# Modulated selective-scan layer with feed-forward and a 160-expert mixture, row by row

A Trainium2 kernel in raw Bass, and a series of changes to it. Each change is traced through the code, then its result is given.

The kernel pushes each row of 512 positions through a modulated selective-scan mixer, a feed-forward part and a top-8 router, and sends it through 80 pairs of routed experts plus one shared block. All engines run at once: while `row_stages(row + 1, ...)` carries the next row through the mixer, the 81 expert blocks of the current row are slotted in at named points and inside the scan loop. In the scan the tensor engine broadcasts B and C rows into PSUM, the scalar engine forms decay factors, the vector engine forms `dbx` and runs the scan, and GPSIMD multiplies by C and adds into `y`. Expert weights stream through a ten-slot ring, and `up_bank`, `comb_bank` and `e_v` alternate between two buffers. Explicit semaphores carry the ordering between engines, and `Signal.by` turns a row and a count within it into the value to wait for.

## The inputs

The reference program's inputs, by name, type and shape:

~~~text
L0_attn_hidden_states: float32 [8, 512, 128]
L0_attn_in_proj_w: float32 [128, 512]
L0_attn_conv_w: float32 [256, 4]
L0_attn_conv_b: float32 [256]
L0_attn_x_proj_w: float32 [256, 96]
L0_attn_dt_proj_w: float32 [64, 256]
L0_attn_dt_proj_b: float32 [256]
L0_attn_dt_ln_w: float32 [64]
L0_attn_b_ln_w: float32 [16]
L0_attn_c_ln_w: float32 [16]
L0_attn_A_log: float32 [256, 16]
L0_attn_D_skip: float32 [256]
L0_attn_out_proj_w: float32 [256, 128]
L0_attn_input_ln_w: float32 [128]
L0_attn_pre_moe_ln_w: float32 [128]
L0_attn_gate_w: float32 [128, 512]
L0_attn_up_w: float32 [128, 512]
L0_attn_down_w: float32 [512, 128]
L0_ffn_router_w: float32 [160, 128]
L0_ffn_expert_bias: float32 [160]
L0_ffn_w_gate: float32 [160, 64, 128]
L0_ffn_w_down: float32 [160, 128, 64]
L0_ffn_w_gate_shared: float32 [64, 128]
L0_ffn_w_down_shared: float32 [128, 64]
L0_c: float32 [8, 128]
L0_wmod: float32 [128, 768]
~~~

## The kernel

This version passes the check below. Parts that the changes do not touch are left out, as marked.

~~~python
from contextlib import ExitStack
import concourse.bass as bass
from concourse import mybir
ALU = mybir.AluOpType
ACT = mybir.ActivationFunctionType
BF16 = mybir.dt.bfloat16
F32 = mybir.dt.float32
AX_X = mybir.AxisListType.X
P = 128
DM = 128
DI = 256
HALVES = DI // P
NS = 16
RANK = 64
TAPS = 4
FF = 512
FB = FF // P
EXPERTS = 160
TOPK = 8
INTER = 64
SCALE = 2.5
PROJ = RANK + 2 * NS
SEQ = 512
TILES = SEQ // P
EPS_LN = 1e-5
EPS_RMS = 1e-6
PAIRS = EXPERTS // 2
GROUPS = EXPERTS // 32
GP = 16
RING = 10
HRING = 5
BLOCKS = PAIRS + 1
LAG = 2
LOOP_PAIRS = 8
BEFORE = 3
STATES_PER_TURN = 4
TURNS = NS // STATES_PER_TURN
PER_TURN = LOOP_PAIRS * GROUPS // TURNS
FIRST_LOOP = BEFORE * GROUPS
FIRST_AFTER = FIRST_LOOP + LOOP_PAIRS * GROUPS
TURN_SHARE = [0, 3, 5, 8, 10]
FFN_BANKS = [(0, 2), (1, 0), (2, 1), (0, 2)]
assert PER_TURN == RING and RING % 2 == 0 and RING % HRING == 0 and FIRST_LOOP % HRING == 0
A_POINTS = {f"a{i + 1}": i for i in range(FIRST_LOOP)}
C_POINTS = {f"c{i + 1}": FIRST_AFTER + i for i in range(BLOCKS - FIRST_AFTER)}
POINTS = {**A_POINTS, **C_POINTS}
class Block:
    def __init__(self, q, slot, pair, lap):
        self.q, self.slot, self.pair, self.lap = q, slot, pair, lap
        self.group, self.h_slot, self.two = slot % GROUPS, slot % HRING, slot % 2
    def before(self, n):
        return Block(self.q - n, (self.slot - n) % RING, None, None)
def block_at(q):
    return Block(q, q % RING, q // GROUPS if q < PAIRS else None, q // RING)
def block_in_turn(turn, k):
    at = FIRST_LOOP + k
    return Block(PER_TURN * turn + at, at % RING, PER_TURN // GROUPS * turn + at // GROUPS, turn + at // RING)
def block_in_lap(lap, k):
    return Block(RING * lap + k, k, RING // GROUPS * lap + k // GROUPS, lap)
class Signal:
    def __init__(self, sem, per_row, credit):
        self.sem, self.per_row, self.credit = sem, per_row, credit
    def by(self, row, k=None):
        return row * self.per_row + (self.per_row if k is None else k) + self.credit
def build(nc, A, out, rows):
    with ExitStack() as ctx:
        def sb(name, shape, dt=F32):
            return ctx.enter_context(nc.sbuf_tensor(name, shape, dt))
        def bank(name, dt=F32):
            return ctx.enter_context(nc.psum_tensor(name, [P, 2048 // (4 if dt == F32 else 2)], dt))
        def sig(name, per_row=1, credit=0):
            return Signal(ctx.enter_context(nc.semaphore(name)), per_row, credit)
# ... lines 73 to 100 left out
        CONV_B, DT_B, D_HALF, IN_LN, PRE_LN, DT_LN = 0, 2, 4, 6, 7, 8
# ... lines 102 to 126 left out
        dtn_tm = sb("dtn_tm", [P, TILES, RANK])
        bcn = sb("bcn", [P, TILES, 2 * NS])
        bcs = sb("bcs", [P, TILES, 2 * NS])
        bc_rem = sb("bc_rem", [P, TILES, 2 * NS])
        bc_parts = sb("bc_parts", [P, TILES, 3, 2 * NS], BF16)
        dtn_cm = sb("dtn_cm", [RANK, SEQ])
        bc_cm = sb("bc_cm", [96, SEQ], BF16)
        dt_min = conv
        dt_exp = conv_th
        dt_ln = z_th
        dt = [sb(f"dt{h}", [P, SEQ]) for h in range(HALVES)]
        dtx = [sb(f"dtx{h}", [P, SEQ]) for h in range(HALVES)]
        c_sb = sb("c_sb", [P, SEQ])
        dbx = [sb(f"dbx{h}", [P, SEQ]) for h in range(HALVES)]
        state = [[sb(f"state{i}{h}", [P, SEQ]) for h in range(HALVES)] for i in range(2)]
        read = [sb(f"read{h}", [P, SEQ]) for h in range(HALVES)]
        y = [sb(f"y{h}", [P, SEQ]) for h in range(HALVES)]
        yz = [sb(f"yz{h}", [P, SEQ]) for h in range(HALVES)]
        hid_tm = sb("hid_tm", [P, TILES, DM])
        ss2 = sb("ss2", [P, TILES])
        ms2 = sb("ms2", [P, TILES])
        r2 = sb("r2", [P, TILES])
        f_th, f_v, f_act = read, dbx, dt + dtx
        att_tm = sb("att_tm", [P, TILES, DM])
        gat_tm = sb("gat_tm", [P, TILES, DM])
# ... lines 152 to 186 left out
        M = [bank("m0"), bank("m1"), bank("m2")]
# ... lines 188 to 235 left out
        mod_dram = nc.dram_tensor("mod_rows", (rows, 6 * DM), F32, kind="Internal").ap()
        x_dram = A["x"].rearrange("b (t p) d -> b p t d", p=P)
        out_dram = out.rearrange("b (t p) d -> b p t d", p=P)
        def tiles_of(ap, row):
            return ap[bass.ds(row, 1)].rearrange("o p t d -> p (o t) d")
        LOADS = [
# ... lines 242 to 256 left out
        N_LOADS = [16 * sum(q == k for q, _, _ in LOADS) for k in range(3)]
        N_PREP = 11
        block = ctx.enter_context(nc.Block())
        @block.sync
        def _(sp):
# ... lines 262 to 264 left out
            for k in range(RING):
                sp.dma_start(w_ring[:, k, :, :], A["experts"][k]).then_inc(w_in[k].sem, 16)
            def refill(row, turn, source):
                for k in range(RING):
                    sp.wait_ge(e_down.sem, e_down.by(row, RING * turn + k + 1))
                    sp.dma_start(w_ring[:, k, :, :], A["experts"][bass.ds(source + k, 1)]
                                 .rearrange("o p a n -> p (o a) n")).then_inc(w_in[k].sem, 16)
# ... lines 272 to 278 left out
        def _(pool):
            for q, dst, src in LOADS:
                if q == 2:
                    pool.dma_start(dst, src).then_inc(c_loaded[2].sem, 16)
            nc.gpsimd.memset(ident[:, :], 0.0).then_inc(ident_zero.sem, 1)
            nc.gpsimd.memset(identb[:, :], 0.0).then_inc(ident_zero.sem, 1)
            nc.gpsimd.memset(pair_sel[:, :, :], 0.0).then_inc(ident_zero.sem, 1)
            nc.gpsimd.memset(row_sel[:, :, :], 0.0).then_inc(ident_zero.sem, 1)
            nc.gpsimd.memset(neg_half[:, :], -0.5).then_inc(ident_zero.sem, 1)
            for i, s in enumerate((read_done, scan_done, dbx_done, c_copied, eo_done, o_out)):
                nc.gpsimd.memset(raised[:, i:i + 1], 0.0).then_inc(s.sem, s.credit)
            pool.wait_ge(ident_zero.sem, 5)
            for t in (ident, identb):
# ... lines 292 to 303 left out
            def spread(slot):
                return mod[:, slot:slot + 1, :].to_broadcast([P, TILES, DM])
            def root(dst, src, n):
                return nc.gpsimd.tensor_tensor(dst, src, neg_half[:, 0:n], ALU.pow)
            def row_stages(m):
                pool.wait_ge(ln1_var.sem, ln1_var.by(m))
                root(rstd1[:, :], var1[:, :], TILES).then_inc(ln1_rs.sem, 1)
                pool.wait_ge(xn_done.sem, xn_done.by(m))
                pool.wait_ge(mod_in.sem, mod_in.by(m))
                nc.gpsimd.tensor_tensor(hs_tm[:, :, :], xn_tm[:, :, :], spread(SC1), ALU.mult).then_inc(hs_done.sem, 1)
                pool.wait_ge(hs_done.sem, hs_done.by(m))
                nc.gpsimd.tensor_tensor(h_tm[:, :, :], hs_tm[:, :, :], spread(SH1), ALU.add).then_inc(h_done.sem, 1)
                pool.wait_ge(ms1_done.sem, ms1_done.by(m))
                root(r1[:, :], ms1[:, :], TILES).then_inc(r1_done.sem, 1)
                pool.wait_ge(ms3_done.sem, ms3_done.by(m))
                root(r3[:, :, :].rearrange("p t k -> p (t k)"), ms3[:, :, :].rearrange("p t k -> p (t k)"), 3 * TILES)\
                    .then_inc(r3_done.sem, 1)
                for h in range(HALVES):
                    pool.wait_ge(y0_done.sem, y0_done.by(m, h + 1))
                    pool.wait_ge(dt_done.sem, dt_done.by(m, h + 1))
                    nc.gpsimd.tensor_tensor(dtx[h][:, :], dt[h][:, :], x2[h][:, :], ALU.mult).then_inc(dtx_done.sem, 1)
                with pool.Fori(0, TURNS) as turn:
                    for s in range(STATES_PER_TURN):
                        for h in range(HALVES):
                            k = STATES_PER_TURN * HALVES * turn + HALVES * s + h
                            pool.wait_ge(scan_done.sem, scan_done.by(m, k + 1))
                            if h == 0:
                                pool.wait_ge(c_copied.sem, c_copied.by(m, STATES_PER_TURN * turn + s + 1))
                            nc.gpsimd.tensor_tensor(read[h][:, :], state[s % 2][h][:, :], c_sb[:, :], ALU.mult)\
                                .then_inc(read_done.sem, 1)
                            pool.wait_ge(read_done.sem, read_done.by(m, k + 1))
                            nc.gpsimd.tensor_tensor(y[h][:, :], y[h][:, :], read[h][:, :], ALU.add)\
                                .then_inc(y_done.sem, 1)
                for h in range(HALVES):
                    pool.wait_ge(y_done.sem, y_done.by(m, 2 * NS - 1 + h))
                    nc.gpsimd.tensor_tensor(yz[h][:, :], y[h][:, :], z2[h][:, :], ALU.mult).then_inc(yz_done.sem, 1)
                pool.wait_ge(ms2_done.sem, ms2_done.by(m))
                root(r2[:, :], ms2[:, :], TILES).then_inc(r2_done.sem, 1)
                pool.wait_ge(att_done.sem, att_done.by(m))
                nc.gpsimd.tensor_tensor(gat_tm[:, :, :], att_tm[:, :, :], spread(G1), ALU.mult).then_inc(gat_done.sem, 1)
                pool.wait_ge(gat_done.sem, gat_done.by(m))
                nc.gpsimd.tensor_tensor(x1_tm[:, :, :], gat_tm[:, :, :], x_tm[:, :, :], ALU.add).then_inc(x1_done.sem, 1)
                pool.wait_ge(ln2_var.sem, ln2_var.by(m))
                root(rstd2[:, :], var2[:, :], TILES).then_inc(ln2_rs.sem, 1)
                pool.wait_ge(xn2_done.sem, xn2_done.by(m))
                nc.gpsimd.tensor_tensor(hs2_tm[:, :, :], xn2_tm[:, :, :], spread(SC2), ALU.mult).then_inc(hs2_done.sem, 1)
                pool.wait_ge(hs2_done.sem, hs2_done.by(m))
                nc.gpsimd.tensor_tensor(h2_tm[:, :, :], hs2_tm[:, :, :], spread(SH2), ALU.add).then_inc(h2_done.sem, 1)
            row_stages(0)
            with pool.Fori(0, rows - 1) as row:
                row_stages(row + 1)
        @block.tensor
        def _(pe):
            def transposed(dst, src, width, idn):
                for t in range(TILES):
                    last = nc.tensor.transpose(dst[0:width, t * P:(t + 1) * P], src(t), idn[:, :])
                return last
            def up(row, e, steady):
                shared = e.pair is None
                if steady:
                    pe.wait_ge(e_vd.sem, e_vd.by(row, e.q - 1))
                if shared:
                    nc.tensor.matmul(up_bank[e.two][0:INTER, :], shared_up[:, :], h2_live[:, :], start=True,
                                     stop=True).then_inc(e_up.sem, 1)
                    return
                pe.wait_ge(w_in[e.slot].sem, w_in[e.slot].by(row, 16 * (e.lap + 1)))
                nc.tensor.matmul(up_bank[e.two][:, :], w_ring[:, e.slot, 0, :], h2_live[:, :], start=True,
                                 stop=True).then_inc(e_up.sem, 1)
                if steady:
                    pe.wait_ge(e_hd.sem, e_hd.by(row, e.q - 1))
                nc.tensor.matmul(comb_bank[e.two][:, :], pair_sel[:, e.pair, :] if isinstance(e.pair, int) else
                                 pair_sel[:, bass.ds(e.pair, 1), :].rearrange("p o n -> p (o n)"),
                                 comb_live[:, e.group, :], start=True, stop=True).then_inc(e_c.sem, 1)
            def down(row, e, first=False, shared=False):
                pe.wait_ge(e_hd.sem, e_hd.by(row, e.q + 1))
                if shared:
                    nc.tensor.matmul(acc_bank[:, :], shared_down[:, :], e_h[0:INTER, e.h_slot, :], start=False,
                                     stop=True).then_inc(e_down.sem, 1)
                else:
                    nc.tensor.matmul(acc_bank[:, :], w_ring[:, e.slot, 1, :], e_h[:, e.h_slot, :], start=first,
                                     stop=False).then_inc(e_down.sem, 1)
            def experts(row, q):
                if q == 0:
                    pe.wait_ge(live_h2.sem, live_h2.by(row))
                    pe.wait_ge(live_comb.sem, live_comb.by(row))
                up(row, block_at(q), steady=q >= 2)
                if q == LAG:
                    pe.wait_ge(eo_done.sem, eo_done.by(row, 0))
                if q >= LAG:
                    down(row, block_at(q - LAG), first=q == LAG)
            def finish_experts(row):
                down(row, block_at(PAIRS - 1))
                down(row, block_at(PAIRS), shared=True)
            def turn_out(row):
                pe.wait_ge(eo_done.sem, eo_done.by(row))
                transposed(M[0], lambda t: e_out[:, t * P:(t + 1) * P], P, ident).then_inc(eT_mm.sem, 1)
            def row_stages(m, at, scan_experts):
                for p in ("a1", "a2", "a3", "a4", "a5"):
                    at(p)
                pe.wait_ge(hn_done.sem, hn_done.by(m))
                transposed(M[0], lambda t: hn_tm[:, t, :], P, ident).then_inc(hT_mm.sem, 1)
                at("a6")
                pe.wait_ge(hT_done.sem, hT_done.by(m))
                for h in range(HALVES):
                    nc.tensor.matmul(M[1 + h][:, :], in_w[:, h * P:(h + 1) * P], h_cm[:, :], start=True, stop=True)\
                        .then_inc(in_mm.sem, 1)
                nc.tensor.matmul(M[0][:, :], in_w[:, DI:DI + P], h_cm[:, :], start=True, stop=True)\
                    .then_inc(in_mm.sem, 1)
                at("a7")
                at("a8")
                pe.wait_ge(conv_done.sem, conv_done.by(m, TAPS))
                nc.tensor.matmul(M[1][:, :], in_w[:, DI + P:], h_cm[:, :], start=True, stop=True)\
                    .then_inc(in_mm.sem, 1)
                at("a9")
# ... lines 418 to 433 left out
                for h in range(HALVES):
                    nc.tensor.matmul(M[2 * (1 - h)][:, :], dtproj_w[:, h * P:(h + 1) * P], dtn_cm[:, :], start=True,
                                     stop=True).then_inc(dt_mm.sem, 1)
                at("a15")
                with pe.Fori(0, TURNS) as turn:
                    pe.wait_ge(bcT_done.sem, bcT_done.by(m))
                    pe.wait_ge(dt_done.sem, dt_done.by(m))
                    for s in range(STATES_PER_TURN):
                        n = STATES_PER_TURN * turn + s
                        pe.wait_ge(dbx_done.sem, dbx_done.by(m, HALVES * n))
                        nc.tensor.matmul(b_bank[:, :], row_sel[:, bass.ds(n, 1), :].rearrange("p o n -> p (o n)"),
                                         bc_cm[:, :], start=True, stop=True).then_inc(b_mm.sem, 1)
                        pe.wait_ge(c_copied.sem, c_copied.by(m, n))
                        nc.tensor.matmul(c_bank[:, :], row_sel[:, bass.ds(n + NS, 1), :].rearrange("p o n -> p (o n)"),
                                         bc_cm[:, :], start=True, stop=True).then_inc(cn_mm.sem, 1)
                        for k in range(TURN_SHARE[s], TURN_SHARE[s + 1]):
                            scan_experts(turn, k)
# ... lines 451 to 488 left out
                for t in range(TILES):
                    last = nc.tensor.matmul(M[1 + t // 3][:, t % 3 * EXPERTS:(t % 3 + 1) * EXPERTS],
                                            h2_cm[:, t * P:(t + 1) * P], router_w[:, :], start=True, stop=True)
                last.then_inc(rt_mm.sem, 1)
                for p in ("c20", "c21", "c22", "c23", "c24", "c25", "c26"):
# ... lines 494 to 502 left out
            pe.wait_ge(c_silu.sem, 1)
            nc.tensor.matmul(M[0][0:rows, :], c_sl[:, :], mod_w[:, 0:512], start=True, stop=True)
            nc.tensor.matmul(M[1][0:rows, 0:256], c_sl[:, :], mod_w[:, 512:768], start=True, stop=True)\
                .then_inc(mod_mm.sem, 1)
            pe.wait_ge(prep.sem, N_PREP)
            pe.wait_ge(c_loaded[2].sem, N_LOADS[2])
            row_stages(0, lambda p: None, lambda turn, k: None)
            with pe.Fori(0, rows - 1) as row:
                def in_scan(turn, k):
                    e = block_in_turn(turn, k)
                    up(row, e, True)
                    down(row, e.before(LAG))
                row_stages(row + 1, lambda p: experts(row, POINTS[p]), in_scan)
                finish_experts(row)
                pe.wait_ge(live_comb.sem, live_comb.by(row + 1))
                turn_out(row)
            for q in range(RING):
                experts(rows - 1, q)
            with pe.Fori(1, PAIRS // RING) as lap:
                for k in range(RING):
                    e = block_in_lap(lap, k)
                    up(rows - 1, e, True)
                    down(rows - 1, e.before(LAG))
            experts(rows - 1, PAIRS)
            finish_experts(rows - 1)
            turn_out(rows - 1)
        @block.scalar
        def _(act):
            for q, dst, src in LOADS:
                if q == 0:
                    act.dma_start(dst, src).then_inc(c_loaded[0].sem, 16)
            def load_row(m):
                act.dma_start(x_tm[:, :, :], tiles_of(x_dram, m)).then_inc(x_in.sem, 16)
                act.dma_start(mod[:, :, :].rearrange("p s d -> p (s d)"),
                              mod_dram[bass.ds(m, 1), :].to_broadcast([P, 6 * DM])).then_inc(mod_in.sem, 16)
            def experts(row, e):
                act.wait_ge(e_up.sem, e_up.by(row, e.q + 1))
                n = INTER if e.pair is None else P
                nc.scalar.activation(e_th[e.two][0:n, :], up_bank[e.two][0:n, :], ACT.Tanh, scale=0.5)\
                    .then_inc(e_tanh.sem, 1)
            def square_sums(src, dst, done):
                for t in range(TILES):
                    nc.scalar.activation(junk[:, t, :], src[:, t, :], ACT.Square, accum_out=dst[:, t:t + 1])\
                        .then_inc(done.sem, 1)
            def row_stages(m, at, scan_experts):
# ... lines 548 to 553 left out
                act.wait_ge(hT_mm.sem, hT_mm.by(m))
                nc.scalar.activation(h_cm[:, :], M[0][:, :], ACT.Copy).then_inc(hT_done.sem, 1)
                at("a6")
                at("a7")
# ... lines 558 to 573 left out
                act.wait_ge(dtT_mm.sem, dtT_mm.by(m))
                nc.scalar.activation(dtn_cm[:, :], M[0][0:RANK, :], ACT.Copy).then_inc(dtT_done.sem, 1)
                act.wait_ge(bcT_mm.sem, bcT_mm.by(m))
                nc.scalar.activation(bc_cm[:, :], Mb[1][0:96, 0:SEQ], ACT.Copy).then_inc(bcT_done.sem, 1)
                at("a14")
                for h in range(HALVES):
# ... lines 580 to 583 left out
                    nc.scalar.activation(dt_ln[h][:, :], dt_exp[h][:, :], ACT.Ln, bias=1.0).then_inc(dtln_done.sem, 1)
                for h in range(HALVES):
                    act.wait_ge(x2_done.sem, x2_done.by(m))
                    nc.scalar.activation(y[h][:, :], x2[h][:, :], ACT.Copy, scale=cols[:, D_HALF + h:D_HALF + h + 1])\
                        .then_inc(y0_done.sem, 1)
                at("a15")
                act.wait_ge(dt_done.sem, dt_done.by(m))
                with act.Fori(0, TURNS) as turn:
                    for s in range(STATES_PER_TURN):
                        n = STATES_PER_TURN * turn + s
                        k = HALVES * n
                        act.wait_ge(cn_mm.sem, cn_mm.by(m, n + 1))
                        act.wait_ge(read_done.sem, read_done.by(m, k))
                        nc.scalar.activation(c_sb[:, :], c_bank[:, :], ACT.Copy).then_inc(c_copied.sem, 1)
                        cut = TURN_SHARE[s], TURN_SHARE[s] + 1, TURN_SHARE[s + 1]
                        for h in range(HALVES):
                            act.wait_ge(scan_done.sem, scan_done.by(m, k + h))
                            nc.scalar.activation(da_bank[:, :], dt[h][:, :], ACT.Exp,
                                                 scale=a_neg[:, h, bass.ds(n, 1)]).then_inc(da_done.sem, 1)
                            for b in range(cut[h], cut[h + 1]):
                                scan_experts(turn, b)
                for p in ("c1", "c2", "c3"):
                    at(p)
                act.wait_ge(hid_done.sem, hid_done.by(m))
                square_sums(hid_tm, ss2, ss2_done)
                for p in ("c4", "c5", "c6"):
                    at(p)
                act.wait_ge(hT2_mm.sem, hT2_mm.by(m))
                nc.scalar.activation(h_cm[:, :], M[1][:, :], ACT.Copy).then_inc(hT2_done.sem, 1)
                at("c7")
                for f in range(FB):
# ... lines 615 to 620 left out
                act.wait_ge(h2T_mm.sem, h2T_mm.by(m))
                nc.scalar.activation(h2_cm[:, :], M[0][:, :], ACT.Copy).then_inc(h2T_done.sem, 1)
                at("c19")
                at("c20")
# ... lines 625 to 628 left out
            def take_live(m):
                act.wait_ge(h2T_done.sem, h2T_done.by(m))
                nc.scalar.activation(h2_live[:, :], h2_cm[:, :], ACT.Copy).then_inc(live_h2.sem, 1)
            def take_sum(row):
                act.wait_ge(e_down.sem, e_down.by(row))
                nc.scalar.activation(e_out[:, :], acc_bank[:, :], ACT.Copy).then_inc(eo_done.sem, 1)
            def store(row):
                act.wait_ge(o_done.sem, o_done.by(row))
                act.dma_start(tiles_of(out_dram, row), o_tm[:, :, :]).then_inc(o_out.sem, 16)
# ... lines 638 to 646 left out
            with act.Fori(0, rows - 1) as row:
                act.wait_ge(live_x1.sem, live_x1.by(row))
                load_row(row + 1)
                row_stages(row + 1, lambda p: experts(row, block_at(POINTS[p])),
                           lambda turn, k: experts(row, block_in_turn(turn, k)))
                act.wait_ge(e_up.sem, e_up.by(row))
                take_live(row + 1)
                take_sum(row)
                store(row)
            for k in range(RING):
                experts(rows - 1, block_at(k))
            with act.Fori(1, PAIRS // RING) as lap:
                for k in range(RING):
                    experts(rows - 1, block_in_lap(lap, k))
            experts(rows - 1, block_at(PAIRS))
            take_sum(rows - 1)
            store(rows - 1)
            act.wait_ge(o_out.sem, o_out.by(rows - 1))
        @block.vector
        def _(dve):
            def experts(row, e):
                shared = e.pair is None
                n = INTER if shared else P
                dve.wait_ge(e_tanh.sem, e_tanh.by(row, e.q + 1))
                nc.vector.scalar_tensor_tensor(out=e_v[e.two][0:n, :], in0=e_th[e.two][0:n, :], scalar=1.0,
                                               in1=up_bank[e.two][0:n, :], op0=ALU.add, op1=ALU.mult)\
                    .then_inc(e_vd.sem, 1)
                dve.wait_ge(e_vd.sem, e_vd.by(row, e.q + 1))
                if not (isinstance(e.q, int) and e.q < HRING):
                    dve.wait_ge(e_down.sem, e_down.by(row, e.q - HRING + 1))
                if shared:
                    nc.vector.tensor_copy(e_h[0:n, e.h_slot, :], e_v[e.two][0:n, :]).then_inc(e_hd.sem, 1)
                    return
                dve.wait_ge(e_c.sem, e_c.by(row, e.q + 1))
                nc.vector.tensor_tensor(e_h[:, e.h_slot, :], e_v[e.two][:, :], comb_bank[e.two][:, :], ALU.mult)\
                    .then_inc(e_hd.sem, 1)
            def count_of(done, m):
                return done.by(m) if isinstance(m, int) else dve.snap(dve.to_reg(done.by(m)))
            def wait_apart(done, count):
                dve.wait_ge(prep.sem, N_PREP)
                dve.wait_ge(done.sem, count)
            def norm_stats(m, count, src, st, st_done, agg, agg_done, var, var_done):
                for t in range(TILES):
                    nc.vector.bn_stats(st[:, t, :], src[:, t, :]).then_inc(st_done.sem, 1)
                wait_apart(st_done, count)
                for t in range(TILES):
                    nc.vector.bn_aggr(agg[:, t, :], st[:, t, :]).then_inc(agg_done.sem, 1)
                dve.wait_ge(agg_done.sem, agg_done.by(m))
                nc.vector.tensor_scalar(var[:, :], agg[:, :, 1], EPS_LN, None, ALU.add).then_inc(var_done.sem, 1)
            def centred(dst, src, agg, rs, done):
                for t in range(TILES):
                    nc.vector.tensor_scalar(dst[:, t, :], src[:, t, :], agg[:, t, 0:1], rs[:, t:t + 1],
                                            ALU.subtract, ALU.mult).then_inc(done.sem, 1)
            def scaled(dst, src, r, done):
                for t in range(TILES):
                    nc.vector.tensor_scalar(dst[:, t, :], src[:, t, :], r[:, t:t + 1], None, ALU.mult)\
                        .then_inc(done.sem, 1)
            def gated(th, src, dst, done):
                nc.vector.scalar_tensor_tensor(out=dst, in0=th, scalar=1.0, in1=src, op0=ALU.add, op1=ALU.mult)\
                    .then_inc(done.sem, 1)
            def convolve(m, h):
                src = M[1 + h]
                dve.wait_ge(in_mm.sem, in_mm.by(m, h + 1))
                nc.vector.tensor_scalar(conv[h][:, :], src[:, :], conv_w[:, h, TAPS - 1:TAPS],
                                        cols[:, CONV_B + h:CONV_B + h + 1], ALU.mult, ALU.add)\
                    .then_inc(conv_done.sem, 1)
                for back in range(1, TAPS):
                    dve.wait_ge(conv_done.sem, conv_done.by(m, TAPS * h + back))
                    nc.vector.scalar_tensor_tensor(out=conv[h][:, back:], in0=src[:, 0:SEQ - back],
                                                   scalar=conv_w[:, h, TAPS - 1 - back:TAPS - back],
                                                   in1=conv[h][:, back:], op0=ALU.mult, op1=ALU.add)\
                        .then_inc(conv_done.sem, 1)
            def thirds(m, src, rem, parts, done):
                nc.vector.tensor_copy(parts(0), src).then_inc(done.sem, 1)
                dve.wait_ge(done.sem, done.by(m, 1))
                nc.vector.tensor_tensor(rem, src, parts(0), ALU.subtract).then_inc(done.sem, 1)
                dve.wait_ge(done.sem, done.by(m, 2))
                nc.vector.tensor_copy(parts(1), rem).then_inc(done.sem, 1)
                dve.wait_ge(done.sem, done.by(m, 3))
                nc.vector.tensor_tensor(parts(2), rem, parts(1), ALU.subtract).then_inc(done.sem, 1)
            def row_stages(m, at, scan_experts):
# ... lines 728 to 787 left out
                at("a15")
                for h in range(HALVES):
                    dve.wait_ge(dtln_done.sem, dtln_done.by(m, h + 1))
                    nc.vector.scalar_tensor_tensor(out=dt[h][:, :], in0=M[2 * (1 - h)][:, :],
                                                   scalar=cols[:, DT_B + h:DT_B + h + 1], in1=dt_ln[h][:, :],
                                                   op0=ALU.add, op1=ALU.max).then_inc(dt_done.sem, 1)
                with dve.Fori(0, TURNS) as turn:
                    dve.wait_ge(dtx_done.sem, dtx_done.by(m))
                    for s in range(STATES_PER_TURN):
                        n = STATES_PER_TURN * turn + s
                        cut = TURN_SHARE[s], TURN_SHARE[s] + 1, TURN_SHARE[s + 1]
                        dve.wait_ge(b_mm.sem, b_mm.by(m, n + 1))
                        for h in range(HALVES):
                            k = HALVES * n + h
                            nc.vector.tensor_tensor(dbx[h][:, :], dtx[h][:, :], b_bank[:, :], ALU.mult)\
                                .then_inc(dbx_done.sem, 1)
                            dve.wait_ge(dbx_done.sem, dbx_done.by(m, k + 1))
                            dve.wait_ge(da_done.sem, da_done.by(m, k + 1))
                            dve.wait_ge(read_done.sem, read_done.by(m, k - 3))
                            nc.vector.tensor_tensor_scan(state[s % 2][h][:, :], da_bank[:, :], dbx[h][:, :], 0.0,
                                                         ALU.mult, ALU.add).then_inc(scan_done.sem, 1)
                            for b in range(cut[h], cut[h + 1]):
                                scan_experts(turn, b)
                for p in ("c1", "c2", "c3"):
                    at(p)
                dve.wait_ge(outp_mm.sem, outp_mm.by(m))
                nc.vector.tensor_tensor(hid_tm[:, :, :], M[0][:, :].rearrange("p (t d) -> p t d", t=TILES),
                                        h_tm[:, :, :], ALU.add).then_inc(hid_done.sem, 1)
                at("c4")
# ... lines 817 to 854 left out
                dve.wait_ge(lexp_done.sem, lexp_done.by(m))
                nc.vector.tensor_scalar(l_one[:, :, :], l_exp[:, :, :], 1.0, None, ALU.add).then_inc(lone_done.sem, 1)
                dve.wait_ge(lone_done.sem, lone_done.by(m))
                for t in range(TILES):
# ... lines 859 to 876 left out
                dve.wait_ge(tops_done.sem, tops_done.by(m, 1))
                nc.vector.tensor_scalar(top_inv[:, :], top_sum[:, :], 1e-9, None, ALU.add).then_inc(tops_done.sem, 1)
                dve.wait_ge(tops_done.sem, tops_done.by(m, 2))
                nc.vector.reciprocal(top_fac[:, :], top_inv[:, :]).then_inc(tops_done.sem, 1)
# ... lines 881 to 890 left out
            def take_live(m):
                dve.wait_ge(combT_mm.sem, combT_mm.by(m))
                for b in range(3):
                    g = min(2, GROUPS - 2 * b)
                    nc.vector.tensor_copy(comb_live[:, 2 * b:2 * b + g, :],
                                          Mb[b][0:96, 0:g * SEQ].rearrange("p (g t) -> p g t", g=g))\
                        .then_inc(live_comb.sem, 1)
            def take_residual(m):
                nc.vector.tensor_copy(x1_live[:, :, :], x1_tm[:, :, :]).then_inc(live_x1.sem, 1)
                nc.vector.tensor_copy(g2_live[:, :], mod[:, G2, :]).then_inc(live_x1.sem, 1)
            def finish_row(row, first):
                dve.wait_ge(eT_mm.sem, eT_mm.by(row))
                nc.vector.tensor_tensor(e_gat[:, :, :], M[0][:, :].rearrange("p (t d) -> p t d", t=TILES),
                                        g2_live[:, :].rearrange("p (o d) -> p o d", o=1)
                                        .to_broadcast([P, TILES, DM]), ALU.mult).then_inc(eg_done.sem, 1)
                dve.wait_ge(eg_done.sem, eg_done.by(row))
                dve.wait_ge(o_out.sem, o_out.by(row, 0))
                nc.vector.tensor_tensor(o_tm[:, :, :], e_gat[:, :, :], x1_live[:, :, :], ALU.add)\
                    .then_inc(o_done.sem, 1)
# ... lines 910 to 912 left out
            flat = mod_all[:, :, :].rearrange("b s d -> b (s d)")
            nc.vector.tensor_scalar(flat[:, 0:512], M[0][0:rows, :], 0.5, None, ALU.mult).then_inc(mod_half.sem, 1)
            nc.vector.tensor_scalar(flat[:, 512:768], M[1][0:rows, 0:256], 0.5, None, ALU.mult).then_inc(mod_half.sem, 1)
            dve.wait_ge(mod_half.sem, 2)
            nc.vector.tensor_scalar(mod_all[:, SC1::3, :], mod_all[:, SC1::3, :], 1.0, None, ALU.add)\
# ... lines 918 to 924 left out
            dve.wait_ge(mod_raw.sem, 3)
            nc.vector.tensor_scalar(mod_abs[:, :, :], mod_abs[:, :, :], 0.25, None, ALU.max).then_inc(mod_raw.sem, 1)
            dve.wait_ge(mod_raw.sem, 4)
            for i, slot in enumerate((G1, G2)):
# ... lines 929 to 934 left out
            for t, scale in ((in_w[:, :], cols[:, IN_LN:IN_LN + 1]), (gate_w[:, :], cols[:, PRE_LN:PRE_LN + 1]),
                             (up_w[:, :], cols[:, PRE_LN:PRE_LN + 1]),
                             (dtproj_w[:, :], cols[0:RANK, DT_LN:DT_LN + 1]), (xproj_w[:, :, :], 0.5),
                             (out_w[:, :, :], 0.5), (down_w[:, :, :], 0.5), (shared_down[:, :], 0.5),
                             (bc_w[:, 0, :], 0.5), (cols[:, D_HALF:D_HALF + 2], 0.5), (a_neg[:, :, :], -1.0)):
                nc.vector.tensor_scalar(t, t, scale, None, ALU.mult).then_inc(prep.sem, 1)
            dve.wait_ge(prep.sem, N_PREP)
            row_stages(0, lambda p: None, lambda turn, k: None)
            take_live(0)
            take_residual(0)
            with dve.Fori(0, rows - 1) as row:
                row_stages(row + 1, lambda p: experts(row, block_at(POINTS[p])),
                           lambda turn, k: experts(row, block_in_turn(turn, k)))
                dve.wait_ge(e_c.sem, e_c.by(row))
                take_live(row + 1)
                finish_row(row, False)
                dve.wait_ge(o_done.sem, o_done.by(row))
                take_residual(row + 1)
            for k in range(RING):
                experts(rows - 1, block_at(k))
            with dve.Fori(1, PAIRS // RING) as lap:
                for k in range(RING):
                    experts(rows - 1, block_in_lap(lap, k))
            experts(rows - 1, block_at(PAIRS))
            finish_row(rows - 1, True)
def kernel(**inputs):
    import numpy as np
    import concourse.bacc as bacc
    from concourse.bass_utils import run_bass_kernel_spmd as run
    i = {k.replace("L0_", ""): np.asarray(v) for k, v in inputs.items()}
    rows = i["attn_hidden_states"].shape[0]
    def lay(a):
        return np.ascontiguousarray(a)
    up = i["ffn_w_gate"].reshape(GROUPS, GP, 2, INTER, DM).transpose(1, 0, 4, 2, 3).reshape(PAIRS, P, P)
    down = i["ffn_w_down"].reshape(GROUPS, GP, 2, DM, INTER).transpose(1, 0, 2, 4, 3).reshape(PAIRS, P, P)
    cols = np.zeros((P, 9), np.float32)
    for at, name in ((0, "attn_conv_b"), (2, "attn_dt_proj_b"), (4, "attn_D_skip"), (6, "attn_input_ln_w"),
                     (7, "attn_pre_moe_ln_w")):
        v = i[name].reshape(-1, P)
        cols[:, at:at + len(v)] = v.T
    cols[:RANK, 8] = i["attn_dt_ln_w"]
    arrays = {
        "x": lay(i["attn_hidden_states"]), "in_w": lay(i["attn_in_proj_w"]), "conv_w": lay(i["attn_conv_w"]),
        "cols": cols, "xproj_w": lay(i["attn_x_proj_w"]), "dtproj_w": lay(i["attn_dt_proj_w"]),
        "b_ln": lay(i["attn_b_ln_w"]),
        "c_ln": lay(i["attn_c_ln_w"]), "a_log": lay(i["attn_A_log"]),
        "out_w": lay(i["attn_out_proj_w"]),
        "gate_w": lay(i["attn_gate_w"]), "up_w": lay(i["attn_up_w"]), "down_w": lay(i["attn_down_w"]),
        "router_cm": lay(i["ffn_router_w"].T), "bias": lay(i["ffn_expert_bias"]),
        "experts": lay(np.stack([up, down], axis=2)),
        "shared_up": lay(i["ffn_w_gate_shared"].T), "shared_down": lay(i["ffn_w_down_shared"].T),
        "c_cm": lay(i["c"].T), "mod_w": lay(i["wmod"]),
    }
    nc = bacc.Bacc("TRN2", target_bir_lowering=False, num_devices=1)
    args = {n: nc.dram_tensor(f"in_{n}", a.shape, F32, kind="ExternalInput").ap() for n, a in arrays.items()}
    out = nc.dram_tensor("out_0", (rows, SEQ, DM), F32, kind="ExternalOutput").ap()
    build(nc, args, out, rows)
    r = run(nc, [{f"in_{n}": a for n, a in arrays.items()}], core_ids=[0])
    return r.results[0]["out_0"]
~~~

## The check

Each version is built for the chip and then run in the instruction-level simulator with its race detector on. The run must end, and the outputs must be finite and agree with the reference within bounds. A version can fail by a data race (a PSUM bank conflict among them), a semaphore race, a deadlock, NaN or inf, wrong values, a read of memory that it has not written, or a refusal by the build. The simulator fills memory that was never written with NaN and refuses most reads of bytes that still belong to an earlier tile.

## Change 1, to the kernel above

~~~diff
--- before.py
+++ after.py
@@ -30,7 +30,7 @@
 RING = 10
 HRING = 5
 BLOCKS = PAIRS + 1
-LAG = 2
+LAG = 3
 LOOP_PAIRS = 8
 BEFORE = 3
 STATES_PER_TURN = 4
@@ -136,7 +136,7 @@
         dt_ln = z_th
         dt = [sb(f"dt{h}", [P, SEQ]) for h in range(HALVES)]
         dtx = [sb(f"dtx{h}", [P, SEQ]) for h in range(HALVES)]
-        c_sb = sb("c_sb", [P, SEQ])
+        c_sb = [sb(f"c_sb{i}", [P, SEQ]) for i in range(2)]
         dbx = [sb(f"dbx{h}", [P, SEQ]) for h in range(HALVES)]
         state = [[sb(f"state{i}{h}", [P, SEQ]) for h in range(HALVES)] for i in range(2)]
         read = [sb(f"read{h}", [P, SEQ]) for h in range(HALVES)]
@@ -329,8 +329,10 @@
                             pool.wait_ge(scan_done.sem, scan_done.by(m, k + 1))
                             if h == 0:
                                 pool.wait_ge(c_copied.sem, c_copied.by(m, STATES_PER_TURN * turn + s + 1))
-                            nc.gpsimd.tensor_tensor(read[h][:, :], state[s % 2][h][:, :], c_sb[:, :], ALU.mult)\
+                            nc.gpsimd.tensor_tensor(read[h][:, :], state[s % 2][h][:, :], c_sb[s % 2][:, :], ALU.mult)\
                                 .then_inc(read_done.sem, 1)
+                        for h in range(HALVES):
+                            k = STATES_PER_TURN * HALVES * turn + HALVES * s + h
                             pool.wait_ge(read_done.sem, read_done.by(m, k + 1))
                             nc.gpsimd.tensor_tensor(y[h][:, :], y[h][:, :], read[h][:, :], ALU.add)\
                                 .then_inc(y_done.sem, 1)
@@ -369,6 +371,9 @@
                 pe.wait_ge(w_in[e.slot].sem, w_in[e.slot].by(row, 16 * (e.lap + 1)))
                 nc.tensor.matmul(up_bank[e.two][:, :], w_ring[:, e.slot, 0, :], h2_live[:, :], start=True,
                                  stop=True).then_inc(e_up.sem, 1)
+            def spread_weights(row, e, steady):
+                if e.pair is None:
+                    return
                 if steady:
                     pe.wait_ge(e_hd.sem, e_hd.by(row, e.q - 1))
                 nc.tensor.matmul(comb_bank[e.two][:, :], pair_sel[:, e.pair, :] if isinstance(e.pair, int) else
@@ -391,8 +396,10 @@
                     pe.wait_ge(eo_done.sem, eo_done.by(row, 0))
                 if q >= LAG:
                     down(row, block_at(q - LAG), first=q == LAG)
+                spread_weights(row, block_at(q), steady=q >= 2)
             def finish_experts(row):
-                down(row, block_at(PAIRS - 1))
+                for back in range(LAG - 1, 0, -1):
+                    down(row, block_at(PAIRS - back))
                 down(row, block_at(PAIRS), shared=True)
             def turn_out(row):
                 pe.wait_ge(eo_done.sem, eo_done.by(row))
@@ -512,6 +519,7 @@
                     e = block_in_turn(turn, k)
                     up(row, e, True)
                     down(row, e.before(LAG))
+                    spread_weights(row, e, True)
                 row_stages(row + 1, lambda p: experts(row, POINTS[p]), in_scan)
                 finish_experts(row)
                 pe.wait_ge(live_comb.sem, live_comb.by(row + 1))
@@ -523,6 +531,7 @@
                     e = block_in_lap(lap, k)
                     up(rows - 1, e, True)
                     down(rows - 1, e.before(LAG))
+                    spread_weights(rows - 1, e, True)
             experts(rows - 1, PAIRS)
             finish_experts(rows - 1)
             turn_out(rows - 1)
@@ -593,8 +602,8 @@
                         n = STATES_PER_TURN * turn + s
                         k = HALVES * n
                         act.wait_ge(cn_mm.sem, cn_mm.by(m, n + 1))
-                        act.wait_ge(read_done.sem, read_done.by(m, k))
-                        nc.scalar.activation(c_sb[:, :], c_bank[:, :], ACT.Copy).then_inc(c_copied.sem, 1)
+                        act.wait_ge(read_done.sem, read_done.by(m, k - HALVES))
+                        nc.scalar.activation(c_sb[s % 2][:, :], c_bank[:, :], ACT.Copy).then_inc(c_copied.sem, 1)
                         cut = TURN_SHARE[s], TURN_SHARE[s] + 1, TURN_SHARE[s + 1]
                         for h in range(HALVES):
                             act.wait_ge(scan_done.sem, scan_done.by(m, k + h))
@@ -671,6 +680,11 @@
                 nc.vector.scalar_tensor_tensor(out=e_v[e.two][0:n, :], in0=e_th[e.two][0:n, :], scalar=1.0,
                                                in1=up_bank[e.two][0:n, :], op0=ALU.add, op1=ALU.mult)\
                     .then_inc(e_vd.sem, 1)
+                if not (isinstance(e.q, int) and e.q == 0):
+                    weigh(row, e.before(1))
+            def weigh(row, e):
+                shared = isinstance(e.q, int) and e.q == PAIRS
+                n = INTER if shared else P
                 dve.wait_ge(e_vd.sem, e_vd.by(row, e.q + 1))
                 if not (isinstance(e.q, int) and e.q < HRING):
                     dve.wait_ge(e_down.sem, e_down.by(row, e.q - HRING + 1))
@@ -798,9 +812,10 @@
                         cut = TURN_SHARE[s], TURN_SHARE[s] + 1, TURN_SHARE[s + 1]
                         dve.wait_ge(b_mm.sem, b_mm.by(m, n + 1))
                         for h in range(HALVES):
-                            k = HALVES * n + h
                             nc.vector.tensor_tensor(dbx[h][:, :], dtx[h][:, :], b_bank[:, :], ALU.mult)\
                                 .then_inc(dbx_done.sem, 1)
+                        for h in range(HALVES):
+                            k = HALVES * n + h
                             dve.wait_ge(dbx_done.sem, dbx_done.by(m, k + 1))
                             dve.wait_ge(da_done.sem, da_done.by(m, k + 1))
                             dve.wait_ge(read_done.sem, read_done.by(m, k - 3))
@@ -946,6 +961,7 @@
                 row_stages(row + 1, lambda p: experts(row, block_at(POINTS[p])),
                            lambda turn, k: experts(row, block_in_turn(turn, k)))
                 dve.wait_ge(e_c.sem, e_c.by(row))
+                weigh(row, block_at(PAIRS))
                 take_live(row + 1)
                 finish_row(row, False)
                 dve.wait_ge(o_done.sem, o_done.by(row))
@@ -956,6 +972,7 @@
                 for k in range(RING):
                     experts(rows - 1, block_in_lap(lap, k))
             experts(rows - 1, block_at(PAIRS))
+            weigh(rows - 1, block_at(PAIRS))
             finish_row(rows - 1, True)
 def kernel(**inputs):
     import numpy as np
~~~

The change raises `LAG` to 3, double-buffers `c_sb`, splits `spread_weights` and `weigh` off to run later, and groups the scan loop's `dbx` products and `read` products by state. Two things are to be checked: whether each `dbx[h]` is rewritten only after the preceding scan of it is known to have finished, and whether each `e_v` buffer is rewritten only after the `weigh` that reads it is known to have finished.

In row 0's stages no expert work runs, and the vector queue per state is product 0, product 1, scan 0, scan 1. Scan 1 of state 0 reads `dbx[1]`. Its `da_done` wait of 2 leads to an exponential that waited for `scan_done` = 1, so only scan 0 is proved. State 1's `b_mm` wait of 2 leads to `dbx_done` = 2, which counts products. The write of `dbx[1]` is then issued with scan 1 uncovered: a race.

Block q + 1 writes the `e_v` buffer that `weigh` for block q - 1 has just been issued to read. Its `e_tanh` wait leads to `up` for q + 1, behind `spread_weights` for q, which waited for `e_hd` = q - 1. That proves `weigh` up to block q - 2, so this is a second race.

A third is `read[0]`, rewritten in state 1 although no wait in the loop covers the `y` addition. That rewrite needs `scan_done` = 3, so it comes behind both state 1 products, and experts start only after row 0's stages. `dbx[1]` is met first.

Verdict: it fails with a data race.

Result: the version failed with a data race.

~~~text
RaceCondition: Single-core race (core 0)
WRITE(dbx1) without proper synchronization with prior op READ(dbx1) which is DVE instruction #70, but this WRITE is only synchronized with DVE instructions through #69.
Prior Instruction I-2853 : DVE TensorScalarPtr wait:S[read_done]>=R[DVE_tmp_2840] out=[dt.float32@state01_set:[[512, 128], [1, 512]]] in=[dt.float32@m2_set:[[512, 128], [1, 512]], 0, dt.float32@dbx1_set:[[512, 128], [1, 512]]] op0=AluOpType.mult reverse0=False op1=AluOpType.add reverse1=False apply_transpose=False is_tensor_scalar_addr=False is_scalar_tensor_tensor=True is_tensor_tensor_scan=True negate_second_output=False  update:S[scan_done]++1
[cut]
~~~

## Change 2, to the kernel above

~~~diff
--- before.py
+++ after.py
@@ -797,10 +797,12 @@
                         n = STATES_PER_TURN * turn + s
                         cut = TURN_SHARE[s], TURN_SHARE[s] + 1, TURN_SHARE[s + 1]
                         dve.wait_ge(b_mm.sem, b_mm.by(m, n + 1))
+                        dve.wait_ge(scan_done.sem, scan_done.by(m, HALVES * n))
+                        for h in range(HALVES):
+                            nc.vector.tensor_tensor(dbx[h][:, :], dtx[h][:, :], b_bank[:, :], ALU.mult)\
+                                .then_inc(dbx_done.sem, 1)
                         for h in range(HALVES):
                             k = HALVES * n + h
-                            nc.vector.tensor_tensor(dbx[h][:, :], dtx[h][:, :], b_bank[:, :], ALU.mult)\
-                                .then_inc(dbx_done.sem, 1)
                             dve.wait_ge(dbx_done.sem, dbx_done.by(m, k + 1))
                             dve.wait_ge(da_done.sem, da_done.by(m, k + 1))
                             dve.wait_ge(read_done.sem, read_done.by(m, k - 3))
~~~

The change issues both halves' `dbx` products for a state before its two scans, after a new vector-engine wait on `scan_done` for `HALVES * n`. Two things are to be checked: whether that count covers the last scan to read each `dbx[h]` before its rewrite, and whether the wait can always be met given what the tensor, scalar and GPSIMD engines wait for.

Scan k = 2n + h adds one to `scan_done`, so within a row the count `HALVES * n` = 2n takes in scans 0 to 2n - 1. From n = 1 on, the last readers of `dbx[0]` and `dbx[1]` before state n's products are scans 2n - 2 and 2n - 1; at n = 1 the wait asks for 2 and both scans of state 0 are in it. The wait stands ahead of both products, so each rewrite has its reader proved finished. At n = 0 of a later row, where `dbx` last served as `f_v`, both products stand behind the `dtx_done` wait, whose GPSIMD products follow the previous row's `att_done`.

Those 2n scans sit earlier in the vector engine's own queue, and their waits on `dbx_done`, `da_done` and `read_done` were passed before the new wait is reached. No other engine can withhold an increment. Nor does one need a state n product meanwhile: exponential 2n - 1 waits for `scan_done` 2n - 1, GPSIMD's product 2n - 1 for `scan_done` 2n, and the `b_bank` matmul of state n for `dbx_done` 2n.

Scan k still waits for `dbx_done` k + 1, and the next `b_bank` matmul for 2n + 2, after both products have read the bank.

Verdict: it passes the check.

Result: the version passed the check.

## Change 3, on top of change 2

~~~diff
--- before.py
+++ after.py
@@ -671,6 +671,11 @@
                 nc.vector.scalar_tensor_tensor(out=e_v[e.two][0:n, :], in0=e_th[e.two][0:n, :], scalar=1.0,
                                                in1=up_bank[e.two][0:n, :], op0=ALU.add, op1=ALU.mult)\
                     .then_inc(e_vd.sem, 1)
+                if not (isinstance(e.q, int) and e.q == 0):
+                    weigh(row, e.before(1))
+            def weigh(row, e):
+                shared = isinstance(e.q, int) and e.q == PAIRS
+                n = INTER if shared else P
                 dve.wait_ge(e_vd.sem, e_vd.by(row, e.q + 1))
                 if not (isinstance(e.q, int) and e.q < HRING):
                     dve.wait_ge(e_down.sem, e_down.by(row, e.q - HRING + 1))
~~~

The change splits the vector engine's `experts` in two, so that each call forms its own `e_v` and then calls `weigh` for the block before it. Two things are to be checked: whether `e_hd` receives every increment that `down` waits for in a row, and whether each `e_v` buffer is rewritten only after the `weigh` that reads it is known to have finished.

Each `weigh` adds one to `e_hd`, and `experts` for block q calls `weigh(row, e.before(1))`, skipping q = 0. Blocks 0 to 80 therefore give `weigh` for blocks 0 to 79: 80 increments. `down(row, block_at(PAIRS), shared=True)` waits for `e_hd.by(row, e.q + 1)`, a count of 81. The tensor engine would stand there for good, but only at the end of a row's expert work.

From block 2 on, each block writes the `e_v` buffer that the `weigh` issued just before it reads. Blocks 21 and 22 are adjacent in the scan loop, since `TURN_SHARE` gives state 2 the range 5 to 8. Block 21's call issues `weigh` for 20, reading `e_v[0]`; block 22 then writes `e_v[0]` after waiting for `e_tanh` = 23. That leads to `up` for 22, which waited for `e_vd` = 21, behind the `comb_bank` matmul of 21 and `down` of 19, which both waited for `e_hd` = 20. Those prove `weigh` through block 19.

`weigh` for 20 waited for `e_vd` = 21, block 20's own write. Its read of `e_v[0]` is uncovered, and this pattern arises long before block 80.

Verdict: it fails with a data race.

Result: the version failed with a data race.

~~~text
RaceCondition: Single-core race (core 0)
WRITE(e_v0) without proper synchronization with prior op READ(e_v0) which is DVE instruction #209, but this WRITE is only synchronized with DVE instructions through #207.
Prior Instruction I-3067 : DVE TensorTensor wait:S[e_c]>=R[DVE_tmp_3064] out=[dt.float32@e_h_set:[[2560, 128], [1, 512]]] in=[dt.float32@e_v0_set:[[512, 128], [1, 512]], dt.float32@comb_bank0_set:[[512, 128], [1, 512]]] op=AluOpType.mult  update:S[e_hd]++1
[cut]
~~~

## Change 4, on top of change 2

~~~diff
--- before.py
+++ after.py
@@ -30,7 +30,7 @@
 RING = 10
 HRING = 5
 BLOCKS = PAIRS + 1
-LAG = 2
+LAG = 3
 LOOP_PAIRS = 8
 BEFORE = 3
 STATES_PER_TURN = 4
@@ -136,7 +136,7 @@
         dt_ln = z_th
         dt = [sb(f"dt{h}", [P, SEQ]) for h in range(HALVES)]
         dtx = [sb(f"dtx{h}", [P, SEQ]) for h in range(HALVES)]
-        c_sb = sb("c_sb", [P, SEQ])
+        c_sb = [sb(f"c_sb{i}", [P, SEQ]) for i in range(2)]
         dbx = [sb(f"dbx{h}", [P, SEQ]) for h in range(HALVES)]
         state = [[sb(f"state{i}{h}", [P, SEQ]) for h in range(HALVES)] for i in range(2)]
         read = [sb(f"read{h}", [P, SEQ]) for h in range(HALVES)]
@@ -329,8 +329,10 @@
                             pool.wait_ge(scan_done.sem, scan_done.by(m, k + 1))
                             if h == 0:
                                 pool.wait_ge(c_copied.sem, c_copied.by(m, STATES_PER_TURN * turn + s + 1))
-                            nc.gpsimd.tensor_tensor(read[h][:, :], state[s % 2][h][:, :], c_sb[:, :], ALU.mult)\
+                            nc.gpsimd.tensor_tensor(read[h][:, :], state[s % 2][h][:, :], c_sb[s % 2][:, :], ALU.mult)\
                                 .then_inc(read_done.sem, 1)
+                        for h in range(HALVES):
+                            k = STATES_PER_TURN * HALVES * turn + HALVES * s + h
                             pool.wait_ge(read_done.sem, read_done.by(m, k + 1))
                             nc.gpsimd.tensor_tensor(y[h][:, :], y[h][:, :], read[h][:, :], ALU.add)\
                                 .then_inc(y_done.sem, 1)
@@ -369,6 +371,9 @@
                 pe.wait_ge(w_in[e.slot].sem, w_in[e.slot].by(row, 16 * (e.lap + 1)))
                 nc.tensor.matmul(up_bank[e.two][:, :], w_ring[:, e.slot, 0, :], h2_live[:, :], start=True,
                                  stop=True).then_inc(e_up.sem, 1)
+            def spread_weights(row, e, steady):
+                if e.pair is None:
+                    return
                 if steady:
                     pe.wait_ge(e_hd.sem, e_hd.by(row, e.q - 1))
                 nc.tensor.matmul(comb_bank[e.two][:, :], pair_sel[:, e.pair, :] if isinstance(e.pair, int) else
@@ -391,8 +396,10 @@
                     pe.wait_ge(eo_done.sem, eo_done.by(row, 0))
                 if q >= LAG:
                     down(row, block_at(q - LAG), first=q == LAG)
+                spread_weights(row, block_at(q), steady=q >= 2)
             def finish_experts(row):
-                down(row, block_at(PAIRS - 1))
+                for back in range(LAG - 1, 0, -1):
+                    down(row, block_at(PAIRS - back))
                 down(row, block_at(PAIRS), shared=True)
             def turn_out(row):
                 pe.wait_ge(eo_done.sem, eo_done.by(row))
@@ -512,6 +519,7 @@
                     e = block_in_turn(turn, k)
                     up(row, e, True)
                     down(row, e.before(LAG))
+                    spread_weights(row, e, True)
                 row_stages(row + 1, lambda p: experts(row, POINTS[p]), in_scan)
                 finish_experts(row)
                 pe.wait_ge(live_comb.sem, live_comb.by(row + 1))
@@ -523,6 +531,7 @@
                     e = block_in_lap(lap, k)
                     up(rows - 1, e, True)
                     down(rows - 1, e.before(LAG))
+                    spread_weights(rows - 1, e, True)
             experts(rows - 1, PAIRS)
             finish_experts(rows - 1)
             turn_out(rows - 1)
@@ -593,8 +602,8 @@
                         n = STATES_PER_TURN * turn + s
                         k = HALVES * n
                         act.wait_ge(cn_mm.sem, cn_mm.by(m, n + 1))
-                        act.wait_ge(read_done.sem, read_done.by(m, k))
-                        nc.scalar.activation(c_sb[:, :], c_bank[:, :], ACT.Copy).then_inc(c_copied.sem, 1)
+                        act.wait_ge(read_done.sem, read_done.by(m, k - HALVES))
+                        nc.scalar.activation(c_sb[s % 2][:, :], c_bank[:, :], ACT.Copy).then_inc(c_copied.sem, 1)
                         cut = TURN_SHARE[s], TURN_SHARE[s] + 1, TURN_SHARE[s + 1]
                         for h in range(HALVES):
                             act.wait_ge(scan_done.sem, scan_done.by(m, k + h))
@@ -671,6 +680,11 @@
                 nc.vector.scalar_tensor_tensor(out=e_v[e.two][0:n, :], in0=e_th[e.two][0:n, :], scalar=1.0,
                                                in1=up_bank[e.two][0:n, :], op0=ALU.add, op1=ALU.mult)\
                     .then_inc(e_vd.sem, 1)
+                if not (isinstance(e.q, int) and e.q == 0):
+                    weigh(row, e.before(1))
+            def weigh(row, e):
+                shared = isinstance(e.q, int) and e.q == PAIRS
+                n = INTER if shared else P
                 dve.wait_ge(e_vd.sem, e_vd.by(row, e.q + 1))
                 if not (isinstance(e.q, int) and e.q < HRING):
                     dve.wait_ge(e_down.sem, e_down.by(row, e.q - HRING + 1))
@@ -948,6 +962,7 @@
                 row_stages(row + 1, lambda p: experts(row, block_at(POINTS[p])),
                            lambda turn, k: experts(row, block_in_turn(turn, k)))
                 dve.wait_ge(e_c.sem, e_c.by(row))
+                weigh(row, block_at(PAIRS))
                 take_live(row + 1)
                 finish_row(row, False)
                 dve.wait_ge(o_done.sem, o_done.by(row))
@@ -958,6 +973,7 @@
                 for k in range(RING):
                     experts(rows - 1, block_in_lap(lap, k))
             experts(rows - 1, block_at(PAIRS))
+            weigh(rows - 1, block_at(PAIRS))
             finish_row(rows - 1, True)
 def kernel(**inputs):
     import numpy as np
~~~

The change raises `LAG` to 3, double-buffers `c_sb`, moves `spread_weights` after `down`, runs `weigh` one block later, and issues both `read` products before the `y` additions. Two things are to be checked: whether each `read[h]` is rewritten only after the `y` addition that reads it is known to have finished, and whether each `e_v` buffer is rewritten only after its `weigh` is known to have finished.

For each state GPSIMD's queue now holds product 0, product 1, addition 0, addition 1. The additions wait for `read_done`, which in state 0 of row 0 reaches 2 and so proves product 1. Addition 0, the reader of `read[0]`, is queued after product 1. State 1's product into `read[0]` waits for `scan_done` = 3 and `c_copied` = 2; the scan and the copy behind these waited on `read_done`, which counts products. `y_done` is waited for only after the loop, so addition 0 is uncovered when `read[0]` is rewritten: a race.

By the Trainium skill's "GPSIMD Engine Reference", each core keeps its 16 partitions and finishes its share before the next instruction, so by that page a core would read before it rewrites; the detector wants a count.

Block q + 1 writes the `e_v` buffer that `weigh` for q - 1 reads. Its `e_tanh` wait leads to `up` for q + 1, behind `spread_weights` for q, which waited for `e_hd` = q - 1: `weigh` through q - 2. That is a second race, but row 0's stages run no experts, so `read[0]` is met first.

Verdict: it fails with a data race.

Result: the version failed with a data race.

~~~text
RaceCondition: Single-core race (core 0)
WRITE(read0) without proper synchronization with prior op READ(read0) which is Pool instruction #44, but this WRITE is only synchronized with Pool instructions through #43.
Prior Instruction I-447 :  PL TensorTensor wait:S[read_done]>=R[Pool_tmp_444] out=[dt.float32@y0_set:[[512, 128], [1, 512]]] in=[dt.float32@y0_set:[[512, 128], [1, 512]], dt.float32@read0_set:[[512, 128], [1, 512]]] op=AluOpType.add  update:S[y_done]++1
Current Instruction I-458 :  PL TensorTensor wait:S[c_copied]>=R[Pool_tmp_455] out=[dt.float32@read0_set:[[512, 128], [1, 512]]] in=[dt.float32@state10_set:[[512, 128], [1, 512]], dt.float32@c_sb1_set:[[512, 128], [1, 512]]] op=AluOpType.mult  update:S[read_done]++1
~~~
